# A change to a kernel

A Trainium2 kernel in raw Bass. Each change is traced through the code before it is run; then its result is given, and at the end why.

## The inputs

The reference program's inputs, by name, type and shape:

~~~text
x: float32 [6250, 256]
src: int32 [200000]
dst: int32 [200000]
edge_weight: float32 [200000]
L0_gnn_weight: float32 [256, 256]
L0_gnn_bias: float32 [256]
L0_mix_Wq: float32 [256, 256]
L0_mix_bq: float32 [256]
L0_mix_Wk: float32 [256, 256]
L0_mix_bk: float32 [256]
L0_mix_Wv: float32 [256, 256]
L0_mix_bv: float32 [256]
L0_mix_Wo: float32 [256, 256]
L0_mix_bo: float32 [256]
L0_mix_W1: float32 [256, 1024]
L0_mix_b1: float32 [1024]
L0_mix_W2: float32 [1024, 256]
L0_mix_b2: float32 [256]
L0_mix_ln1_g: float32 [256]
L0_mix_ln1_b: float32 [256]
L0_mix_ln2_g: float32 [256]
L0_mix_ln2_b: float32 [256]
L0_ffn_gamma: float32 [256]
L0_ffn_beta: float32 [256]
L0_ffn_Wr: float32 [256, 8]
L0_ffn_br: float32 [8]
L0_ffn_W1: float32 [8, 256, 512]
L0_ffn_b1: float32 [8, 512]
L0_ffn_W2: float32 [8, 512, 256]
L0_ffn_b2: float32 [8, 256]
~~~

## The kernel

This version passes the check below. Parts that the changes do not touch are left out, as marked.

~~~python
import concourse.bass as bass
# ... lines 2 to 7 stand in the diff
ACT = mybir.ActivationFunctionType
ds = bass.ds
P = 128
N = 6250
NE = 200000
D = 256
KC = D // P
# ... lines 15 to 18 left out
E = 8
H = 512
HC = H // P
EPS = 1e-5
NB = -(-N // P)
LASTN = N - (NB - 1) * P
GB = 4
FULL = NB // GB
# ... lines 27 to 44 left out
def wait(eng, sem, value, passed=None):
    eng.wait_ge(sem, value)
def wait_apart(eng, sem, value, passed):
    eng.wait_ge(sem, value)
    eng.sem_inc(passed, 1)
class Chain:
    def __init__(self, eng, sem, passed=None):
        self.eng, self.sem, self.base, self.off, self.k, self.passed = eng, sem, 0, 0, 0, passed
    def __call__(self, ins, apart=False):
        self.k += 1
        ins.then_inc(self.sem, 1)
        (wait_apart if apart else wait)(self.eng, self.sem, self.off + (self.base + self.k), self.passed)
    def turn(self, i, per):
        self.base, self.off, self.k = self.base + self.k, i * per, 0
    def end_turn(self, per):
        assert self.k == per, (self.k, per)
    def after(self, turns, per):
        self.base, self.off, self.k = self.base + turns * per, 0, 0
def over_groups(eng, chain, per, body):
    if chain is not None:
        chain.turn(0, 0)
    with eng.Fori(0, FULL) as g:
        if chain is not None:
            chain.off, chain.k = g * per, 0
        body(g, GB)
        if chain is not None:
            chain.end_turn(per)
# ... lines 72 to 81 stand in the diff
        def sem(name):
# ... lines 83 to 97 stand in the diff
        base = alloc(early, "base", [P, NB])
# ... lines 99 to 118 left out
        xn = mid[:, 0, :].rearrange("p (t d) -> p t d", t=GB)
# ... lines 120 to 124 left out
        wo_sb = alloc(early, "wo_sb", [P, KC, D])
# ... lines 126 to 132 stand in the diff
        kneg = alloc(early, "kneg", [P, 2, D])
        kphi = alloc(early, "kphi", [P, 2, D])
        vaug = alloc(early, "vaug", [P, 2, KC, P + 4])
        sup_sb = alloc(early, "sup_sb", [P, GB, D])
# ... lines 137 to 153 left out
        h1 = alloc(early, "h1", [P, GB, D])
        tmp = alloc(early, "tmp", [P, GB, D])
# ... lines 156 to 185 stand in the diff
        x_in = sem("x_in")
# ... lines 187 to 219 left out
        sup_read = sem("sup_read")
        sup_stored = sem("sup_stored")
        kvacc_done = sem("kvacc_done")
        kvbd_done = sem("kvbd_done")
        xn2_done = sem("xn2_done")
# ... lines 225 to 241 left out
        var2_done = sem("var2_done")
        std2_done = sem("std2_done")
        mix_done = sem("mix_done")
        tab_in = [sem(f"tab_in{h}") for h in range(2)]
        gathered = [sem(f"gathered{h}") for h in range(2)]
        hot_done = [sem(f"hot_done{h}") for h in range(2)]
# ... lines 248 to 282 stand in the diff
            split = (P - 1) * EC
# ... lines 284 to 288 left out
            sp.dma_start(R[:, 0:NB - 1, :], x[0:(NB - 1) * P, :].rearrange("(t p) d -> p t d", p=P)).then_inc(x_in, 16)
            sp.dma_start(R[0:LASTN, NB - 1, :], x[(NB - 1) * P:N, :]).then_inc(x_in, 16)
# ... lines 291 to 297 stand in the diff
            with nc.allow_non_contiguous_dma(reason="bias columns, a few kilobytes"):
# ... lines 299 to 301 left out
            def stage(it, h):
                col = it * (2 * SH) + h * SH
                sp.dma_start(st_rec[h][:, :, :], rec[:, ds(col, SH), :]).then_inc(staged[h], 16)
                sp.dma_start(st_pos[h][:, :], pos_i[:, ds(col, SH)]).then_inc(staged[h], 16)
# ... lines 306 to 314 left out
            def load_slots(it, h):
                sp.dma_start(st_tab[h][:, :, :], table[:, ds(it * (2 * HT) + h * HT, HT), :]).then_inc(tab_in[h], 16)
# ... lines 317 to 324 left out
            for h in range(2):
# ... lines 326 to 360 stand in the diff
            seq(pool.memset(ones[:, :], 1.0))
            seq(pool.iota(iota_row[:, :], [[1, P]], base=0, channel_multiplier=0, allow_small_or_imprecise_dtypes=True))
            seq(pool.iota(iota_g[:, :], [[1, NG]], base=0, channel_multiplier=0, allow_small_or_imprecise_dtypes=True))
            seq(pool.affine_select(out=ident[:, :], in_=ones[:, :], compare_op=ALU.is_equal, fill=0.0, base=0,
# ... lines 365 to 382 left out
            pool.wait_ge(sup_stored, 16 * (FULL + 1))
# ... lines 384 to 390 left out
            pool.wait_ge(mix_done, FULL + 1)
# ... lines 392 to 398 left out
        def _(pe):
# ... lines 400 to 411 left out
            def transposes(nb, source, banks, done):
                for c in range(KC):
                    for j in range(nb):
                        last = pe.transpose(ps[banks[c]][:, j * P:(j + 1) * P], source[:, j, c * P:(c + 1) * P], ident[:, :])
                last.then_inc(done, 1)
            pe.wait_ge(mixw_in, 16 * MIXW_DMAS)
# ... lines 418 to 449 left out
            def pass2(g, nb):
                T = nb * P
                pe.wait_ge(xn2_done, g + 1)
# ... lines 453 to 501 left out
            with pe.Fori(1, GATHER_STEPS) as it:
# ... lines 503 to 555 stand in the diff
            act.wait_ge(z_ready, 1)
# ... lines 557 to 560 left out
            act.activation(rstd[:, :], mv[:, :, 1], ACT.Sqrt, bias=eps_col[:, 0:1]).then_inc(std_done, 1)
            def copy_transposed(g, nb, wait, to, done):
                T = nb * P
                act.wait_ge(wait, g + 1)
                act.activation(to[:, 0, 0:T], ps[0][:, 0:T], ACT.Copy)
                act.activation(to[:, 1, 0:T], ps[1][:, 0:T], ACT.Copy).then_inc(done, 1)
            def pass1(g, nb):
                copy_transposed(g, nb, tr_done, xnT, trc_done)
                for j in range(nb):
                    n = g * GB + (j + 1)
                    act.wait_ge(kneg_done, n)
                    act.activation(kneg[:, j % 2, :], kneg[:, j % 2, :], ACT.Exp).then_inc(kexp_done, 1)
                    act.wait_ge(sup_done, n)
                    act.activation(sup_sb[:, j, :], ps[4 + j % 2 * 2][:, 0:D], ACT.Copy).then_inc(sup_read, 1)
                act.wait_ge(sup_read, g * GB + nb)
                act.dma_start(support[ds(g * (GB * P), nb * P), :].rearrange("(t p) d -> p t d", p=P),
                              sup_sb[:, 0:nb, :]).then_inc(sup_stored, 16)
                act.wait_ge(sup_stored, g * 16 + 16)
            over_groups(act, None, 0, pass1)
# ... lines 580 to 585 stand in the diff
                act.wait_ge(var1_done, g + 1)
                act.activation(grs[:, 0:nb], gmv[:, 0:nb, 1], ACT.Sqrt, bias=eps_col[:, 0:1]).then_inc(std1_done, 1)
                copy_transposed(g, nb, trh_done, hT, trhc_done)
                for f in range(FC):
# ... lines 590 to 596 stand in the diff
                for c in range(CARRY):
# ... lines 598 to 628 stand in the diff
            ebi, eai, eci = eb[:, :].bitcast(I32), ea[:, :].bitcast(I32), ec[:, :].bitcast(I32)
            seq(dve.memset(ebi[:, TAILE:EC], N))
            seq(dve.memset(eai[:, TAILE:EC], 0))
            dve.memset(ec[:, TAILE:EC], 0.0).then_inc(e_ready, 1)
            dve.memset(R[:, NB - 1, :], 0.0).then_inc(r_ready, 1)
# ... lines 634 to 652 left out
            dve.sem_inc(counts_done, 1)
# ... lines 654 to 659 left out
            dve.sem_inc(gb_done, 1)
# ... lines 661 to 673 left out
            dve.sem_inc(flags_done, 1)
# ... lines 675 to 690 left out
            dve.tensor_tensor(out=pos_i[:, 0:EC], in0=eci, in1=eb[:, :], op=ALU.add).then_inc(pos_done, 1)
# ... lines 692 to 696 left out
            dve.tensor_tensor(out=dest_i[:, :], in0=dest_f[:, :], in1=iota_g[:, :], op=ALU.add).then_inc(dest_done, 1)
# ... lines 698 to 709 left out
            dve.sem_inc(var_done, 1)
            dve.wait_ge(std_done, 1)
            seq(dve.reciprocal(out=rstd[:, :], in_=rstd[:, :]))
            def normalise(g, nb, to, source, dynamic):
                for j in range(nb):
                    n = g * GB + j
                    s = source[:, ds(n, 1), :].rearrange("p a d -> p (a d)") if dynamic else source[:, j, :]
                    last = dve.tensor_scalar(out=to[:, j, :], in0=s, scalar1=mv[:, ds(n, 1), 0:1].rearrange("p a d -> p (a d)"),
                                             scalar2=rstd[:, ds(n, 1)], op0=ALU.subtract, op1=ALU.mult)
                return last
            dve.wait_ge(mixw_in, 16 * MIXW_DMAS)
            def pass1(g, nb):
                normalise(g, nb, xn, R, True).then_inc(xn_done, 1)
                for j in range(nb):
# ... lines 724 to 731 left out
                    dve.tensor_tensor(out=vaug[:, j % 2, :, 0:P], in0=bank[:, D:2 * D].rearrange("p (c e) -> p c e", c=KC),
                                      in1=bkv_b[:, D:2 * D].rearrange("p (c e) -> p c e", c=KC), op=ALU.add).then_inc(kv_read, 1)
                    dve.wait_ge(kexp_done, n)
                    dve.scalar_tensor_tensor(out=kphi[:, j % 2, :], in0=kraw[:, j % 2, :], scalar=0.0, in1=kneg[:, j % 2, :],
                                             op0=ALU.max, op1=ALU.add).then_inc(kphi_done, 1)
# ... lines 737 to 745 left out
            def wide(row, nb):
                return row_b[:, row:row + 1, :].to_broadcast([P, nb, D])
            def layer_norm(nb, t, affine, to, var_ready, std_ready, g, s=stats, m=gmv, r=grs):
                for j in range(nb):
                    last = dve.bn_stats(out=s[:, j, :], in_=t[:, j, :])
                seq(last, apart=True)
                for j in range(nb):
                    last = dve.bn_aggr(out=m[:, j, :], in_=s[:, j, :])
                last.then_inc(var_ready, 1)
                dve.wait_ge(std_ready, g + 1)
                seq(dve.reciprocal(out=r[:, 0:nb], in_=r[:, 0:nb]))
                for j in range(nb):
                    if affine is None:
                        last = dve.tensor_scalar(out=to(j), in0=t[:, j, :], scalar1=m[:, j, 0:1], scalar2=r[:, j:j + 1],
                                                 op0=ALU.subtract, op1=ALU.mult)
                    else:
                        last = dve.scalar_tensor_tensor(out=t[:, j, :], in0=t[:, j, :], scalar=m[:, j, 0:1], in1=affine[0],
                                                        op0=ALU.subtract, op1=ALU.mult)
                if affine is not None:
                    seq(last)
                    for j in range(nb):
                        last = dve.scalar_tensor_tensor(out=to(j), in0=t[:, j, :], scalar=r[:, j:j + 1], in1=affine[1],
                                                        op0=ALU.mult, op1=ALU.add)
                return last
# ... lines 770 to 775 stand in the diff
                                      op0=ALU.add, op1=ALU.min).then_inc(qneg_done, 1)
                    last = dve.tensor_scalar(out=qphi[:, hh, 0:T], in0=ps[2 + hh][:, 0:T], scalar1=bq_col[:, hh:hh + 1], scalar2=0.0,
                                             op0=ALU.add, op1=ALU.max)
# ... lines 779 to 800 left out
                layer_norm(nb, tmp, (row_b[:, 2, :], row_b[:, 3, :]), lambda j: h1[:, j, :], var1_done, std1_done, g).then_inc(h1_done, 1)
                dve.wait_ge(trh_done, g + 1)
                dve.wait_ge(h1_done, g + 1)
                seq(dve.tensor_tensor(out=h1[:, 0:nb, :], in0=h1[:, 0:nb, :], in1=wide(1, nb), op=ALU.add))
                dve.wait_ge(ff2_done, g + 1)
                for q in range(-(-nb // 2)):
                    w = min(2, nb - 2 * q)
# ... lines 808 to 816 stand in the diff
                dve.wait_ge(tab_in[h], it * 16 + 16)
                if wait_free:
                    dve.wait_ge(summed[h], it * HALF_G)
                for k in range(HT):
                    last = dve.tensor_scalar(out=hot[h][:, k, :], in0=iota_row[:, :], scalar1=st_tab[h][:, k, 1:2],
                                             scalar2=st_tab[h][:, k, 2:3], op0=ALU.is_equal, op1=ALU.mult)
                last.then_inc(hot_done[h], 1)
            def carry_on(it, h, wait_stored):
                for q in range(HALF_G):
# ... lines 826 to 829 left out
                    dve.scalar_tensor_tensor(out=carry[:, c, :], in0=carry[:, (c - 1) % CARRY, :],
                                             scalar=keep[:, ds(it * CARRY + c, 1)], in1=ps[c][:, 0:D],
                                             op0=ALU.mult, op1=ALU.add).then_inc(carried, 1)
# ... lines 833 to 841 left out
            step(1, False, True)
# ... lines 843 to 904 stand in the diff
          "L0_mix_b2", "L0_mix_ln1_g", "L0_mix_ln1_b", "L0_mix_ln2_g", "L0_mix_ln2_b", "L0_ffn_gamma", "L0_ffn_beta",
# ... lines 906 to 920 left out
~~~

## The check

Each version is built for the chip and then run in the instruction-level simulator with its race detector on. The run must end, and the outputs must be finite and agree with the reference within bounds. A version can fail by a data race, a semaphore race, a deadlock, NaN or inf, wrong values, a read of memory that it has not written, or a refusal by the build. The simulator fills memory that was never written with NaN and refuses most reads of bytes that still belong to an earlier tile.

## Change 1, to the kernel above

~~~diff
--- before.py
+++ after.py
@@ -2,6 +2,7 @@
 from concourse import mybir
 from contextlib import ExitStack
 F32 = mybir.dt.float32
+F32R = mybir.dt.float32r
 I32 = mybir.dt.int32
 U32 = mybir.dt.uint32
 ALU = mybir.AluOpType
@@ -72,10 +73,31 @@
     if chain is not None:
         chain.after(FULL, per)
     body(FULL, 1)
+LO_CREDIT, GELU_CREDIT, DOWN_CREDIT, READ_CREDIT = 2, 1, 2 * GB, GB
+PREPARE_SEQ = 4 + 2 + 3 + 4 + 4
+def over_pairs(eng, chain, per, body):
+    assert FULL % 2 == 0
+    if chain is not None:
+        chain.turn(0, 0)
+    with eng.Fori(0, FULL // 2 - 1) as i:
+        if chain is not None:
+            chain.off, chain.k = i * per, 0
+        over_pairs.turn = i
+        for k in range(2):
+            body(i * 2 + k, k, GB, GB)
+        if chain is not None:
+            chain.end_turn(per)
+    if chain is not None:
+        chain.after(FULL // 2 - 1, per)
+    body(FULL - 2, 0, GB, GB)
+    body(FULL - 1, 1, GB, 1)
+    body(FULL, 0, 1, 0)
 def program(nc, x, src, dst, edge_weight, gnn_w, gnn_b, Wq, bq, Wk, bk, Wv, bv, Wo, bo,
             W1, b1, W2, b2, ln1_g, ln1_b, ln2_g, ln2_b, gamma, beta, Wr, br, eW1, eb1, eW2, eb2, out):
     support = nc.dram_tensor("support", (NB * P, D), F32).ap()
     slots = nc.dram_tensor("slots", (P * NT + (ECP - EC) * P, 4), F32).ap()
+    xnb = nc.dram_tensor("xnb", (NB * P, D), F32).ap()
+    resid = nc.dram_tensor("resid", (NB * P, D), F32).ap()
     agg = nc.dram_tensor("agg", ((NB + NG) * P, D), F32).ap()
     ctx = ExitStack()
     with ctx:
@@ -83,15 +105,15 @@
             return ctx.enter_context(nc.semaphore(name))
         def alloc(stack, name, shape, dt=F32):
             return stack.enter_context(nc.sbuf_tensor(name, shape, dt))
-        R = alloc(ctx, "R", [P, NB, D])
         ident = alloc(ctx, "ident", [P, P])
         iota_row = alloc(ctx, "iota_row", [P, P])
         ones = alloc(ctx, "ones", [P, P])
         eps_col = alloc(ctx, "eps_col", [P, 1])
-        mv = alloc(ctx, "mv", [P, NB, 2])
-        rstd = alloc(ctx, "rstd", [P, NB])
         ps = [ctx.enter_context(nc.psum_tensor(f"ps{i}", [P, 512], F32)) for i in range(8)]
         early = ExitStack()
+        R = alloc(early, "R", [P, NB, D])
+        mv = alloc(early, "mv", [P, NB, 2])
+        rstd = alloc(early, "rstd", [P, NB])
         rec = alloc(early, "rec", [P, ECP, 4])
         pos_i = alloc(early, "pos_i", [P, ECP], I32)
         cnt = alloc(early, "cnt", [P, NB])
@@ -126,7 +148,7 @@
         w1_sb = alloc(early, "w1_sb", [P, KC, FF])
         w2_sb = alloc(early, "w2_sb", [P, FC, D])
         bkv_b = alloc(early, "bkv_b", [P, 2 * D])
-        row_b = alloc(early, "row_b", [P, 6, D])
+        row_b = alloc(early, "row_b", [P, 7, D])
         bq_col = alloc(early, "bq_col", [P, KC])
         b1_col = alloc(early, "b1_col", [P, FC])
         kraw = alloc(early, "kraw", [P, 2, D])
@@ -156,30 +178,31 @@
         hT = alloc(early, "hT", [P, KC, GB * P])
         early.close()
         late = ExitStack()
-        zT = alloc(late, "zT", [P, NB, KC, P])
-        ew1_sb = alloc(late, "ew1_sb", [P, E, KC, H])
-        ew2_sb = alloc(late, "ew2_sb", [P, E, HC, D])
+        up_w = [alloc(late, f"up_w{k}", [P, E, KC, H], F32R) for k in range(2)]
+        down_w = [alloc(late, f"down_w{k}", [P, E, HC, D], F32R) for k in range(2)]
+        hid = alloc(late, "hid", [P, 2, GB * P])
+        hid_s = [alloc(late, f"hid_s{k}", [P, 2, HC, GB * P], F32R) for k in range(2)]
+        z_s = [alloc(late, f"z_s{k}", [P, 2, KC, GB * P], F32R) for k in range(2)]
+        work = alloc(late, "work", [P, 4, GB * D])
+        y = [work[:, k, :].rearrange("p (t d) -> p t d", d=D) for k in range(2)]
+        ag = work[:, 2, :].rearrange("p (t d) -> p t d", d=D)
+        xb = work[:, 3, :].rearrange("p (t d) -> p t d", d=D)
+        router_f = alloc(late, "router_f", [P, KC, E])
+        router_w = [alloc(late, f"router_w{k}", [P, KC, E], F32R) for k in range(2)]
         eb1_col = alloc(late, "eb1_col", [P, E * HC])
         eb2_sb = alloc(late, "eb2_sb", [E, D])
-        wr_sb = alloc(late, "wr_sb", [P, KC, E])
         br_b = alloc(late, "br_b", [P, E])
-        lrow_b = alloc(late, "lrow_b", [P, 3, D])
-        wfg = alloc(late, "wfg", [P, GB, E])
-        hid = alloc(late, "hid", [P, 2, HC, GB * P])
-        xg = hid[:, 0, 0:2, :].rearrange("p a (t d) -> p (a t) d", d=D)
-        ag = hid[:, 0, 2:4, :].rearrange("p a (t d) -> p (a t) d", d=D)
-        zg = hid[:, 1, 0:2, :].rearrange("p a (t d) -> p (a t) d", d=D)
-        zTg = hid[:, 1, 2:4, :].rearrange("p a (t d) -> p (a t) d", d=KC * P).rearrange("p t (c q) -> p t c q", c=KC)
+        lrow_b = alloc(late, "lrow_b", [P, 2, D])
         lstats = alloc(late, "lstats", [P, GB, 6])
         lmv = alloc(late, "lmv", [P, GB, 2])
         lrs = alloc(late, "lrs", [P, GB])
         logit = alloc(late, "logit", [P, GB, E])
         top = alloc(late, "top", [P, GB, 8])
         topi = alloc(late, "topi", [P, GB, 8], U32)
-        topf = alloc(late, "topf", [P, NB, 2])
-        gw = alloc(late, "gw", [P, NB, 4])
-        wfull = alloc(late, "wfull", [P, NB, E])
-        wtmp = alloc(late, "wtmp", [P, NB, E])
+        topf = alloc(late, "topf", [P, GB, 2])
+        gw = alloc(late, "gw", [P, GB, 4])
+        wfull = [alloc(late, f"wfull{k}", [P, GB, E]) for k in range(2)]
+        wtmp = alloc(late, "wtmp", [P, GB, E])
         wfT = alloc(late, "wfT", [E, GB * P])
         late.close()
         edges_in = sem("edges_in")
@@ -248,35 +271,37 @@
         summed = [sem(f"summed{h}") for h in range(2)]
         carried = sem("carried")
         agg_stored = [sem(f"agg_stored{c}") for c in range(CARRY)]
+        xnb_ready = sem("xnb_ready")
+        xnb_stored = sem("xnb_stored")
+        resid_stored = sem("resid_stored")
         late_in = sem("late_in")
-        ew_in = sem("ew_in")
-        rg_in = sem("rg_in")
-        rx_done = sem("rx_done")
-        varA_done = sem("varA_done")
-        stdA_done = sem("stdA_done")
-        varB_done = sem("varB_done")
-        stdB_done = sem("stdB_done")
+        stage_in = [sem(f"stage_in{k}") for k in range(2)]
+        whi_done = sem("whi_done")
+        wlo_done = sem("wlo_done")
+        group_in = [sem(f"group_in{k}") for k in range(2)]
+        var_t = sem("var_t")
+        std_t = sem("std_t")
         z_done = sem("z_done")
-        trz_done = sem("trz_done")
-        trzc_done = sem("trzc_done")
+        zt_done = sem("zt_done")
+        zhi_done = sem("zhi_done")
+        zlo_done = sem("zlo_done")
         logit_done = sem("logit_done")
-        logit_read = sem("logit_read")
         gap_done = sem("gap_done")
-        gexp_done = sem("gexp_done")
+        exp_done = sem("exp_done")
         wfull_done = sem("wfull_done")
-        wfg_done = sem("wfg_done")
         wft_done = sem("wft_done")
         wftc_done = sem("wftc_done")
         bias_done = sem("bias_done")
         bias_read = sem("bias_read")
         up_done = sem("up_done")
         gelu_done = sem("gelu_done")
+        hi_done = sem("hi_done")
+        lo_done = sem("lo_done")
         down_done = sem("down_done")
         down_read = sem("down_read")
-        y_done = sem("y_done")
-        out_stored = sem("out_stored")
-        MIXW_DMAS = 17
-        LATE_DMAS = 7
+        out_stored = [sem(f"out_stored{k}") for k in range(2)]
+        MIXW_DMAS = 18
+        LATE_DMAS = 6
         block = ctx.enter_context(nc.Block())
         @block.sync
         def _(sp):
@@ -291,7 +316,7 @@
             for w, a in ((wg_sb[:, :, :], gnn_w), (wkv_sb[:, :, 0:D], Wk), (wkv_sb[:, :, D:2 * D], Wv),
                          (wq_sb[:, :, :], Wq), (wo_sb[:, :, :], Wo), (w1_sb[:, :, :], W1), (w2_sb[:, :, :], W2)):
                 sp.dma_start(w, a.rearrange("(c p) n -> p c n", p=P)).then_inc(mixw_in, 16)
-            for n, a in enumerate((bo, b2, ln1_g, ln1_b, ln2_g, ln2_b)):
+            for n, a in enumerate((bo, b2, ln1_g, ln1_b, ln2_g, ln2_b, gnn_b)):
                 sp.dma_start(row_b[:, n, :], a.partition_broadcast(P)).then_inc(mixw_in, 16)
             sp.dma_start(bkv_b[:, 0:D], bk.partition_broadcast(P)).then_inc(mixw_in, 16)
             sp.dma_start(bkv_b[:, D:2 * D], bv.partition_broadcast(P)).then_inc(mixw_in, 16)
@@ -326,35 +351,55 @@
                 sp.wait_ge(gathered[h], GATHER_STEPS * 16 * HT)
             for c in range(CARRY):
                 sp.wait_ge(agg_stored[c], NG // CARRY * 16)
-            for n, a in enumerate((gnn_b, gamma, beta)):
+            for k in range(2):
+                sp.wait_ge(resid_stored, 16 * (FULL + 1))
+                sp.wait_ge(xnb_stored, 16 * (FULL + 1))
+            for n, a in enumerate((gamma, beta)):
                 sp.dma_start(lrow_b[:, n, :], a.partition_broadcast(P)).then_inc(late_in, 16)
             sp.dma_start(br_b[:, :], br.partition_broadcast(P)).then_inc(late_in, 16)
             sp.dma_start(eb2_sb[:, :], eb2).then_inc(late_in, 16)
-            sp.dma_start(wr_sb[:, :, :], Wr.rearrange("(c p) n -> p c n", p=P)).then_inc(late_in, 16)
+            sp.dma_start(router_f[:, :, :], Wr.rearrange("(c p) n -> p c n", p=P)).then_inc(late_in, 16)
             with nc.allow_non_contiguous_dma(reason="bias columns, a few kilobytes"):
                 sp.dma_start(eb1_col[:, :], eb1.rearrange("e (c p) -> p (e c)", p=P)).then_inc(late_in, 16)
-            def load_group(g, nb):
-                row = g * (GB * P)
+            for e in range(E):
+                if e >= 2:
+                    sp.wait_ge(wlo_done, 2 * (e - 1))
+                sp.dma_start(work[:, 2 * (e % 2), :].rearrange("p (c n) -> p c n", c=KC),
+                             eW1[e, :, :].rearrange("(c p) n -> p c n", p=P)).then_inc(stage_in[e % 2], 16)
+                sp.dma_start(work[:, 2 * (e % 2) + 1, :].rearrange("p (c n) -> p c n", c=HC),
+                             eW2[e, :, :].rearrange("(c p) n -> p c n", p=P)).then_inc(stage_in[e % 2], 16)
+            sp.wait_ge(wlo_done, 2 * E + 1)
+            def store_group(g, k, nb):
+                sp.wait_ge(down_read, g * (E * GB) + (E * nb + READ_CREDIT))
                 if nb == GB:
-                    sp.dma_start(xg[:, :, :], x[ds(row, GB * P), :].rearrange("(t p) d -> p t d", p=P)).then_inc(rg_in, 16)
+                    sp.dma_start(out[ds(g * (GB * P), GB * P), :].rearrange("(t p) d -> p t d", p=P),
+                                 y[k]).then_inc(out_stored[k], 16)
                 else:
-                    sp.dma_start(xg[0:LASTN, 0, :], x[row:N, :]).then_inc(rg_in, 16)
-                sp.dma_start(ag[:, 0:nb, :], agg[ds(row, nb * P), :].rearrange("(t p) d -> p t d", p=P)).then_inc(rg_in, 16)
-            load_group(0, GB)
-            sp.dma_start(ew1_sb[:, :, :, :], eW1.rearrange("e (c p) n -> p e c n", p=P)).then_inc(ew_in, 16)
-            sp.dma_start(ew2_sb[:, :, :, :], eW2.rearrange("e (c p) n -> p e c n", p=P)).then_inc(ew_in, 16)
-            with sp.Fori(1, FULL) as g:
-                sp.wait_ge(rx_done, g)
-                load_group(g, GB)
-            sp.wait_ge(rx_done, FULL)
-            load_group(FULL, 1)
-            with sp.Fori(0, FULL) as g:
-                sp.wait_ge(y_done, g + 1)
-                sp.dma_start(out[ds(g * (GB * P), GB * P), :].rearrange("(t p) d -> p t d", p=P),
-                             R[:, ds(g * GB, GB), :]).then_inc(out_stored, 16)
-            sp.wait_ge(y_done, FULL + 1)
-            sp.dma_start(out[FULL * GB * P:N, :], R[0:LASTN, NB - 1, :]).then_inc(out_stored, 16)
-            sp.wait_ge(out_stored, 16 * (FULL + 1))
+                    sp.dma_start(out[g * (GB * P):N, :], y[k][0:LASTN, 0, :]).then_inc(out_stored[k], 16)
+            def load_group(n, k, nb, before):
+                row = n * (GB * P)
+                if before:
+                    sp.wait_ge(zt_done, n * KC)
+                for to, a in ((ag, agg), (xb, xnb)):
+                    sp.dma_start(to[:, 0:nb, :], a[ds(row, nb * P), :].rearrange("(t p) d -> p t d", p=P)).then_inc(group_in[k], 16)
+                if before == 2:
+                    sp.wait_ge(out_stored[k], (n // 2 if isinstance(n, int) else before_pairs[0]) * 16)
+                sp.dma_start(y[k][:, 0:nb, :], resid[ds(row, nb * P), :].rearrange("(t p) d -> p t d", p=P)).then_inc(group_in[k], 16)
+            before_pairs = [0]
+            load_group(0, 0, GB, 0)
+            load_group(1, 1, GB, 1)
+            store_group(0, 0, GB)
+            with sp.Fori(1, FULL // 2) as i:
+                before_pairs[0] = i
+                load_group(i * 2, 0, GB, 2)
+                store_group(i * 2 - 1, 1, GB)
+                load_group(i * 2 + 1, 1, GB, 2)
+                store_group(i * 2, 0, GB)
+            load_group(FULL, 0, 1, 2)
+            store_group(FULL - 1, 1, GB)
+            store_group(FULL, 0, 1)
+            sp.wait_ge(out_stored[0], 16 * (FULL // 2 + 1))
+            sp.wait_ge(out_stored[1], 16 * (FULL // 2))
         @block.gpsimd
         def _(pool):
             seq = Chain(pool, pool_seq)
@@ -503,53 +548,80 @@
                 for h in range(2):
                     sum_half(it, h, True)
             pe.wait_ge(late_in, 16 * LATE_DMAS)
-            def route(g, nb):
-                pe.wait_ge(z_done, g + 1)
-                transposes(nb, zg, (2, 3), trz_done)
-                pe.wait_ge(trzc_done, g + 1)
+            def split_product(to, a, b, first=True, last=True):
+                for n, (s, m) in enumerate(((0, 0), (0, 1), (1, 0))):
+                    ins = pe.matmul(to, lhsT=a(s), rhs=b(m), start=(first and n == 0), stop=(last and n == 2))
+                return ins
+            def prepare(slot, n, k, nb):
+                if slot in (2, 3):
+                    c = slot - 2
+                    pe.wait_ge(z_done, n + 1)
+                    if c:
+                        pe.wait_ge(zlo_done, n * KC + 1)
+                    for j in range(nb):
+                        last = pe.transpose(ps[3][:, j * P:(j + 1) * P], ag[:, j, c * P:(c + 1) * P], ident[:, :])
+                    last.then_inc(zt_done, 1)
+                if slot == 4:
+                    pe.wait_ge(zlo_done, n * KC + KC)
+                    pe.wait_ge(wlo_done, 2 * E + 1)
+                    for j in range(nb):
+                        for c in range(KC):
+                            last = split_product(ps[3][:, j * E:(j + 1) * E], lambda s: z_s[s][:, k, c, j * P:(j + 1) * P],
+                                                 lambda m: router_w[m][:, c, :], c == 0, c == KC - 1)
+                    last.then_inc(logit_done, 1)
+                if slot == 6:
+                    pe.wait_ge(wfull_done, n + 1)
+                    for j in range(nb):
+                        last = pe.transpose(ps[3][0:E, j * P:(j + 1) * P], wfull[k][:, j, :], ident[:, :])
+                    last.then_inc(wft_done, 1)
+                if slot in (7, 8):
+                    h = slot - 7
+                    if h == 0:
+                        pe.wait_ge(wftc_done, n + 1)
+                    else:
+                        pe.wait_ge(bias_read, n * 2 + 1)
+                    for j in range(2 * h, min(nb, 2 * h + 2)):
+                        last = pe.matmul(ps[3][:, (j % 2) * D:(j % 2 + 1) * D], lhsT=wfT[:, j * P:(j + 1) * P],
+                                         rhs=eb2_sb[:, :], start=True, stop=True)
+                    if nb > 2 * h:
+                        last.then_inc(bias_done, 1)
+            def up(g, e, k, nb):
+                T = nb * P
+                for f in range(HC):
+                    c = e * HC + f
+                    if f == 0:
+                        pe.wait_ge(gelu_done, g * (E * HC) + (c + GELU_CREDIT))
+                    if f == 3:
+                        pe.wait_ge(gelu_done, g * (E * HC) + (c - 2 + GELU_CREDIT))
+                    for kc in range(KC):
+                        last = split_product(ps[f % 3][:, 0:T], lambda s: up_w[s][:, e, kc, f * P:(f + 1) * P],
+                                             lambda m: z_s[m][:, k, kc, 0:T], kc == 0, kc == KC - 1)
+                    last.then_inc(up_done, 1)
+            def down(g, e, nb):
+                pe.wait_ge(lo_done, g * (E * HC) + (e * HC + HC + LO_CREDIT))
                 for j in range(nb):
-                    for c in range(KC):
-                        last = pe.matmul(ps[4][:, j * E:(j + 1) * E], lhsT=zTg[:, j, c, :], rhs=wr_sb[:, c, :],
-                                         start=(c == 0), stop=(c == KC - 1))
-                last.then_inc(logit_done, 1)
-            over_groups(pe, None, 0, route)
-            pe.wait_ge(wfull_done, 1)
-            pe.wait_ge(ew_in, 32)
-            def experts(g, nb):
-                T = nb * P
-                pe.wait_ge(wfg_done, g + 1)
-                for j in range(nb):
-                    last = pe.transpose(ps[0][0:E, j * P:(j + 1) * P], wfg[:, j, :], ident[:, :])
-                last.then_inc(wft_done, 1)
-                pe.wait_ge(wftc_done, g + 1)
-                for j in range(nb):
-                    last = pe.matmul(ps[4 + j][:, 0:D], lhsT=wfT[:, j * P:(j + 1) * P], rhs=eb2_sb[:, :], start=True, stop=True)
-                last.then_inc(bias_done, 1)
-                def up(e):
+                    read = (e - 1) * nb + j + 1 if e else j + 1 - GB
+                    pe.wait_ge(down_read, g * (E * GB) + (read + READ_CREDIT))
                     for f in range(HC):
-                        if e:
-                            pe.wait_ge(gelu_done, g * (E * HC) + ((e - 1) * HC + f + 1))
-                        for c in range(KC):
-                            last = pe.matmul(ps[f][:, 0:T], lhsT=ew1_sb[:, e, c, f * P:(f + 1) * P],
-                                             rhs=zT[:, ds(g * GB, nb), c, :], start=(c == 0), stop=(c == KC - 1))
-                        last.then_inc(up_done, 1)
-                def down(e):
-                    pe.wait_ge(gelu_done, g * (E * HC) + (e + 1) * HC)
-                    for j in range(nb):
-                        if e == 0:
-                            pe.wait_ge(bias_read, g * GB + (j + 1))
-                        else:
-                            pe.wait_ge(down_read, g * (E * GB) + ((e - 1) * nb + j + 1))
-                        for f in range(HC):
-                            last = pe.matmul(ps[4 + j][:, 0:D], lhsT=hid[:, e % 2, f, j * P:(j + 1) * P],
-                                             rhs=ew2_sb[:, e, f, :], start=(f == 0), stop=(f == HC - 1))
-                        last.then_inc(down_done, 1)
-                up(0)
+                        last = split_product(ps[4 + j][:, 0:D], lambda s: hid_s[s][:, e % 2, f, j * P:(j + 1) * P],
+                                             lambda m: down_w[m][:, e, f, :], f == 0, f == HC - 1)
+                    last.then_inc(down_done, 1)
+            def group(g, k, nb, nb_next):
                 for e in range(E):
                     if e + 1 < E:
-                        up(e + 1)
-                    down(e)
-            over_groups(pe, None, 0, experts)
+                        up(g, e + 1, k, nb)
+                    elif nb_next:
+                        up(g + 1, 0, 1 - k, nb_next)
+                    down(g, e, nb)
+                    if e == 0:
+                        prepare(8, g, k, nb)
+                    if nb_next:
+                        prepare(e, g + 1, 1 - k, nb_next)
+            for slot in range(8):
+                prepare(slot, 0, 0, GB)
+            pe.wait_ge(wlo_done, 2 * E + 1)
+            up(0, 0, 0, GB)
+            over_pairs(pe, None, 0, group)
         @block.scalar
         def _(act):
             seq = Chain(act, act_seq)
@@ -580,6 +652,8 @@
             def pass2(g, nb):
                 T = nb * P
                 copy_transposed(g, nb, tr2_done, xnT, trc2_done)
+                act.wait_ge(xnb_ready, g + 1)
+                act.dma_start(xnb[ds(g * (GB * P), T), :].rearrange("(t p) d -> p t d", p=P), sup_sb[:, 0:nb, :]).then_inc(xnb_stored, 16)
                 for hh in range(KC):
                     act.wait_ge(qneg_done, g * KC + (hh + 1))
                     act.activation(qneg[:, hh, 0:T], qneg[:, hh, 0:T], ACT.Exp).then_inc(qexp_done, 1)
@@ -590,7 +664,11 @@
                     act.wait_ge(ff1_done, g * FC + (f + 1))
                     act.activation(uT[:, f, 0:T], ps[4 + f % 2][:, 0:T], ACT.Relu, bias=b1_col[:, f:f + 1]).then_inc(relu_done, 1)
                 act.wait_ge(var2_done, g + 1)
+                act.wait_ge(xnb_stored, g * 16 + 16)
                 act.activation(grs[:, 0:nb], gmv[:, 0:nb, 1], ACT.Sqrt, bias=eps_col[:, 0:1]).then_inc(std2_done, 1)
+                act.wait_ge(mix_done, g + 1)
+                act.dma_start(resid[ds(g * (GB * P), T), :].rearrange("(t p) d -> p t d", p=P), h1[:, 0:nb, :]).then_inc(resid_stored, 16)
+                act.wait_ge(resid_stored, g * 16 + 16)
             over_groups(act, None, 0, pass2)
             act.wait_ge(dest_done, 1)
             with act.Fori(0, GATHER_STEPS) as it:
@@ -598,31 +676,53 @@
                     where = act.value_load(dest_i[0:1, ds(it * CARRY + c, 1)], min_val=0, max_val=NB + NG - 1)
                     act.wait_ge(carried, it * CARRY + (c + 1))
                     act.dma_start(agg[ds(where * P, P), :], carry[:, c, :]).then_inc(agg_stored[c], 16)
-            def route(g, nb):
-                act.wait_ge(varA_done, g + 1)
-                act.activation(lrs[:, 0:nb], lmv[:, 0:nb, 1], ACT.Sqrt, bias=eps_col[:, 0:1]).then_inc(stdA_done, 1)
-                act.wait_ge(varB_done, g + 1)
-                act.activation(lrs[:, 0:nb], lmv[:, 0:nb, 1], ACT.Sqrt, bias=eps_col[:, 0:1]).then_inc(stdB_done, 1)
-                act.wait_ge(trz_done, g + 1)
-                for c in range(KC):
-                    ins = act.activation(zT[:, ds(g * GB, nb), c, :], ps[2 + c][:, 0:nb * P].rearrange("p (t q) -> p t q", q=P), ACT.Copy)
-                    last = act.activation(zTg[:, 0:nb, c, :], ps[2 + c][:, 0:nb * P].rearrange("p (t q) -> p t q", q=P), ACT.Copy)
-                last.then_inc(trzc_done, 1)
-            over_groups(act, None, 0, route)
-            act.wait_ge(gap_done, 1)
-            act.activation(gw[:, :, 1], gw[:, :, 0], ACT.Exp).then_inc(gexp_done, 1)
-            def experts(g, nb):
+            act.wait_ge(late_in, 16 * LATE_DMAS)
+            act.activation(router_w[0][:, :, :], router_f[:, :, :], ACT.Copy).then_inc(whi_done, 1)
+            for e in range(E):
+                act.wait_ge(stage_in[e % 2], 32 * (e // 2 + 1))
+                for n, w in enumerate((up_w, down_w)):
+                    act.activation(w[0][:, e, :, :].rearrange("p c n -> p (c n)"), work[:, 2 * (e % 2) + n, :],
+                                   ACT.Copy).then_inc(whi_done, 1)
+            def prepare(slot, n, k, nb):
                 T = nb * P
-                act.wait_ge(wft_done, g + 1)
-                act.activation(wfT[:, 0:T], ps[0][0:E, 0:T], ACT.Copy).then_inc(wftc_done, 1)
+                if slot == 0:
+                    act.wait_ge(var_t, n + 1)
+                    act.activation(lrs[:, 0:nb], lrs[:, 0:nb], ACT.Sqrt).then_inc(std_t, 1)
+                if slot in (2, 3):
+                    c = slot - 2
+                    act.wait_ge(zt_done, n * KC + (c + 1))
+                    act.activation(z_s[0][:, k, c, 0:T], ps[3][:, 0:T], ACT.Copy).then_inc(zhi_done, 1)
+                if slot == 5:
+                    act.wait_ge(gap_done, n + 1)
+                    act.activation(gw[:, 0:nb, 1], gw[:, 0:nb, 0], ACT.Exp).then_inc(exp_done, 1)
+                if slot == 6:
+                    act.wait_ge(wft_done, n + 1)
+                    act.activation(wfT[:, 0:T], ps[3][0:E, 0:T], ACT.Copy).then_inc(wftc_done, 1)
+            def hidden(g, e, nb):
+                T = nb * P
+                for f in range(HC):
+                    n = e * HC + f + 1
+                    act.wait_ge(up_done, g * (E * HC) + n)
+                    act.wait_ge(lo_done, g * (E * HC) + (n - 2 + LO_CREDIT))
+                    act.activation(hid[:, f % 2, 0:T], ps[f % 3][:, 0:T], ACT.Gelu,
+                                   bias=eb1_col[:, e * HC + f:e * HC + f + 1]).then_inc(gelu_done, 1)
+                    if f == 0:
+                        used = (e - 1) * nb if e >= 2 else (e - 1) * GB
+                        act.wait_ge(down_done, g * (E * GB) + (used + DOWN_CREDIT))
+                    act.wait_ge(gelu_done, g * (E * HC) + (n + GELU_CREDIT))
+                    act.activation(hid_s[0][:, e % 2, f, 0:T], hid[:, f % 2, 0:T], ACT.Copy).then_inc(hi_done, 1)
+            def group(g, k, nb, nb_next):
                 for e in range(E):
-                    for f in range(HC):
-                        act.wait_ge(up_done, g * (E * HC) + (e * HC + f + 1))
-                        if f == 0 and e >= 2:
-                            act.wait_ge(down_done, g * (E * GB) + (e - 1) * nb)
-                        act.activation(hid[:, e % 2, f, 0:T], ps[f][:, 0:T], ACT.Gelu,
-                                       bias=eb1_col[:, e * HC + f:e * HC + f + 1]).then_inc(gelu_done, 1)
-            over_groups(act, None, 0, experts)
+                    if e + 1 < E:
+                        hidden(g, e + 1, nb)
+                    elif nb_next:
+                        hidden(g + 1, 0, nb_next)
+                    if nb_next:
+                        prepare(e, g + 1, 1 - k, nb_next)
+            for slot in range(8):
+                prepare(slot, 0, 0, GB)
+            hidden(0, 0, GB)
+            over_pairs(act, None, 0, group)
         @block.vector
         def _(dve):
             seq = Chain(dve, dve_seq, dve_passed)
@@ -770,6 +870,8 @@
             def pass2(g, nb):
                 T = nb * P
                 normalise(g, nb, xn, R, True).then_inc(xn2_done, 1)
+                dve.wait_ge(xn2_done, g + 1)
+                dve.tensor_tensor(out=sup_sb[:, 0:nb, :], in0=xn[:, 0:nb, :], in1=wide(6, nb), op=ALU.add).then_inc(xnb_ready, 1)
                 dve.wait_ge(q_done, g + 1)
                 for hh in range(KC):
                     dve.tensor_scalar(out=qneg[:, hh, 0:T], in0=ps[2 + hh][:, 0:T], scalar1=bq_col[:, hh:hh + 1], scalar2=0.0,
@@ -808,9 +910,9 @@
                     last = dve.tensor_tensor(out=tmp[:, 2 * q:2 * q + w, :], in0=h1[:, 2 * q:2 * q + w, :],
                                              in1=ps[6 + q][:, 0:w * D].rearrange("p (t d) -> p t d", d=D), op=ALU.add)
                 seq(last)
-                layer_norm(nb, tmp, (row_b[:, 4, :], row_b[:, 5, :]),
-                           lambda j: R[:, ds(g * GB + j, 1), :].rearrange("p a d -> p (a d)"), var2_done, std2_done, g).then_inc(mix_done, 1)
-            PASS2_SEQ = 13
+                seq(layer_norm(nb, tmp, (row_b[:, 4, :], row_b[:, 5, :]), lambda j: tmp[:, j, :], var2_done, std2_done, g))
+                dve.tensor_tensor(out=h1[:, 0:nb, :], in0=tmp[:, 0:nb, :], in1=R[:, ds(g * GB, nb), :], op=ALU.add).then_inc(mix_done, 1)
+            PASS2_SEQ = 14
             over_groups(dve, seq, PASS2_SEQ, pass2)
             dve.wait_ge(mix_done, FULL + 1)
             def select(it, h, wait_free):
@@ -843,62 +945,113 @@
             with dve.Fori(2, GATHER_STEPS) as it:
                 step(it, True, True)
             carry_on(GATHER_STEPS - 1, 1, True)
-            dve.wait_ge(late_in, 16 * LATE_DMAS)
-            def route(g, nb):
-                dve.wait_ge(rg_in, g * 32 + 32)
-                seq(normalise(g, nb, zg, xg, False))
-                seq(dve.tensor_tensor(out=ag[:, 0:nb, :], in0=ag[:, 0:nb, :], in1=zg[:, 0:nb, :], op=ALU.add))
-                seq(dve.tensor_tensor(out=ag[:, 0:nb, :], in0=ag[:, 0:nb, :], in1=lrow_b[:, 0:1, :].to_broadcast([P, nb, D]), op=ALU.add))
-                seq(dve.scalar_tensor_tensor(out=ag[:, 0:nb, :], in0=ag[:, 0:nb, :], scalar=0.0, in1=xg[:, 0:nb, :],
-                                             op0=ALU.max, op1=ALU.add))
-                seq(dve.tensor_tensor(out=R[:, ds(g * GB, nb), :], in0=R[:, ds(g * GB, nb), :], in1=ag[:, 0:nb, :], op=ALU.add))
-                dve.sem_inc(rx_done, 1)
-                seq(dve.tensor_copy(out=zg[:, 0:nb, :], in_=R[:, ds(g * GB, nb), :]))
-                seq(layer_norm(nb, zg, None, lambda j: zg[:, j, :], varA_done, stdA_done, g, lstats, lmv, lrs))
-                layer_norm(nb, zg, (lrow_b[:, 1, :], lrow_b[:, 2, :]), lambda j: zg[:, j, :], varB_done, stdB_done, g,
-                           lstats, lmv, lrs).then_inc(z_done, 1)
-                dve.wait_ge(logit_done, g + 1)
-                seq(dve.tensor_tensor(out=logit[:, 0:nb, :], in0=ps[4][:, 0:nb * E].rearrange("p (t e) -> p t e", e=E),
-                                      in1=br_b[:, None, :].to_broadcast([P, nb, E]), op=ALU.add), apart=True)
+            dve.sem_inc(lo_done, LO_CREDIT)
+            dve.sem_inc(gelu_done, GELU_CREDIT)
+            dve.sem_inc(down_done, DOWN_CREDIT)
+            dve.sem_inc(down_read, READ_CREDIT)
+            dve.wait_ge(whi_done, 1)
+            dve.tensor_tensor(out=router_w[1][:, :, :], in0=router_f[:, :, :], in1=router_w[0][:, :, :].bitcast(F32),
+                              op=ALU.subtract).then_inc(wlo_done, 1)
+            for e in range(E):
+                for n, w in enumerate((up_w, down_w)):
+                    dve.wait_ge(whi_done, 2 * e + n + 2)
+                    dve.tensor_tensor(out=w[1][:, e, :, :].rearrange("p c n -> p (c n)"), in0=work[:, 2 * (e % 2) + n, :],
+                                      in1=w[0][:, e, :, :].rearrange("p c n -> p (c n)").bitcast(F32),
+                                      op=ALU.subtract).then_inc(wlo_done, 1)
+            def prepare(slot, n, k, nb, pair):
+                T = nb * P
+                if slot == 0:
+                    dve.wait_ge(group_in[k], pair * 48 + 48)
+                    seq(dve.tensor_tensor(out=xb[:, 0:nb, :], in0=ag[:, 0:nb, :], in1=xb[:, 0:nb, :], op=ALU.add))
+                    seq(dve.scalar_tensor_tensor(out=y[k][:, 0:nb, :], in0=xb[:, 0:nb, :], scalar=0.0, in1=y[k][:, 0:nb, :],
+                                                 op0=ALU.max, op1=ALU.add))
+                    for j in range(nb):
+                        last = dve.bn_stats(out=lstats[:, j, :], in_=y[k][:, j, :])
+                    seq(last, apart=True)
+                    for j in range(nb):
+                        last = dve.bn_aggr(out=lmv[:, j, :], in_=lstats[:, j, :])
+                    seq(last)
+                    dve.tensor_scalar(out=lrs[:, 0:nb], in0=lmv[:, 0:nb, 1], scalar1=1.0 + EPS, scalar2=EPS * EPS,
+                                      op0=ALU.mult, op1=ALU.add).then_inc(var_t, 1)
+                if slot == 1:
+                    dve.wait_ge(std_t, n + 1)
+                    seq(dve.reciprocal(out=lrs[:, 0:nb], in_=lrs[:, 0:nb]))
+                    for j in range(nb):
+                        last = dve.scalar_tensor_tensor(out=ag[:, j, :], in0=y[k][:, j, :], scalar=lmv[:, j, 0:1],
+                                                        in1=lrow_b[:, 0, :], op0=ALU.subtract, op1=ALU.mult)
+                    seq(last)
+                    for j in range(nb):
+                        last = dve.scalar_tensor_tensor(out=ag[:, j, :], in0=ag[:, j, :], scalar=lrs[:, j:j + 1],
+                                                        in1=lrow_b[:, 1, :], op0=ALU.mult, op1=ALU.add)
+                    last.then_inc(z_done, 1)
+                if slot in (2, 3):
+                    c = slot - 2
+                    dve.wait_ge(zhi_done, n * KC + (c + 1))
+                    dve.tensor_tensor(out=z_s[1][:, k, c, 0:T], in0=ps[3][:, 0:T], in1=z_s[0][:, k, c, 0:T].bitcast(F32),
+                                      op=ALU.subtract).then_inc(zlo_done, 1)
+                if slot == 4:
+                    dve.wait_ge(logit_done, n + 1)
+                    seq(dve.tensor_tensor(out=logit[:, 0:nb, :], in0=ps[3][:, 0:nb * E].rearrange("p (t e) -> p t e", e=E),
+                                          in1=br_b[:, None, :].to_broadcast([P, nb, E]), op=ALU.add), apart=True)
+                    for j in range(nb):
+                        last = dve.max(out=top[:, j, :], in_=logit[:, j, :])
+                    seq(last, apart=True)
+                    for j in range(nb):
+                        last = dve.max_index(out=topi[:, j, :], in_max=top[:, j, :], in_values=logit[:, j, :])
+                    seq(last)
+                    dve.tensor_tensor(out=gw[:, 0:nb, 0], in0=top[:, 0:nb, 1], in1=top[:, 0:nb, 0], op=ALU.subtract).then_inc(gap_done, 1)
+                if slot == 5:
+                    seq(dve.tensor_copy(out=topf[:, 0:nb, :], in_=topi[:, 0:nb, 0:2]))
+                    dve.wait_ge(exp_done, n + 1)
+                    seq(dve.tensor_scalar(out=gw[:, 0:nb, 2], in0=gw[:, 0:nb, 1], scalar1=1.0, scalar2=None, op0=ALU.add))
+                    seq(dve.reciprocal(out=gw[:, 0:nb, 2], in_=gw[:, 0:nb, 2]))
+                    seq(dve.tensor_tensor(out=gw[:, 0:nb, 3], in0=gw[:, 0:nb, 1], in1=gw[:, 0:nb, 2], op=ALU.mult))
+                    for m, to in enumerate((wfull[k], wtmp)):
+                        seq(dve.tensor_tensor(out=to[:, 0:nb, :], in0=iota_row[:, None, 0:E].to_broadcast([P, nb, E]),
+                                              in1=topf[:, 0:nb, m:m + 1].to_broadcast([P, nb, E]), op=ALU.is_equal))
+                        seq(dve.tensor_tensor(out=to[:, 0:nb, :], in0=to[:, 0:nb, :],
+                                              in1=gw[:, 0:nb, 2 + m:3 + m].to_broadcast([P, nb, E]), op=ALU.mult))
+                    dve.tensor_tensor(out=wfull[k][:, 0:nb, :], in0=wfull[k][:, 0:nb, :], in1=wtmp[:, 0:nb, :],
+                                      op=ALU.add).then_inc(wfull_done, 1)
+                    dve.wait_ge(wfull_done, n + 1)
+                if slot in (7, 8):
+                    h = slot - 7
+                    if nb > 2 * h:
+                        w = min(2, nb - 2 * h)
+                        dve.wait_ge(bias_done, n * 2 + (h + 1))
+                        dve.tensor_tensor(out=y[k][:, 2 * h:2 * h + w, :], in0=y[k][:, 2 * h:2 * h + w, :],
+                                          in1=ps[3][:, 0:w * D].rearrange("p (t d) -> p t d", d=D), op=ALU.add).then_inc(bias_read, 1)
+                        dve.wait_ge(bias_read, n * 2 + (h + 1))
+            def low_parts(g, e, nb):
+                for f in range(HC):
+                    dve.wait_ge(hi_done, g * (E * HC) + (e * HC + f + 1))
+                    dve.tensor_tensor(out=hid_s[1][:, e % 2, f, 0:nb * P], in0=hid[:, f % 2, 0:nb * P],
+                                      in1=hid_s[0][:, e % 2, f, 0:nb * P].bitcast(F32), op=ALU.subtract).then_inc(lo_done, 1)
+            def add_expert(g, e, k, nb):
                 for j in range(nb):
-                    seq(dve.max(out=top[:, j, :], in_=logit[:, j, :]), apart=True)
-                    seq(dve.max_index(out=topi[:, j, :], in_max=top[:, j, :], in_values=logit[:, j, :]), apart=True)
-                seq(dve.tensor_tensor(out=gw[:, ds(g * GB, nb), 0], in0=top[:, 0:nb, 1], in1=top[:, 0:nb, 0], op=ALU.subtract))
-                seq(dve.tensor_copy(out=topf[:, ds(g * GB, nb), :], in_=topi[:, 0:nb, 0:2]))
-            over_groups(dve, seq, 6 + 2 + 1 + 3 + 1 + 2 * GB + 2, route)
-            dve.sem_inc(gap_done, 1)
-            dve.wait_ge(gexp_done, 1)
-            seq(dve.tensor_scalar(out=gw[:, :, 2], in0=gw[:, :, 1], scalar1=1.0, scalar2=None, op0=ALU.add))
-            seq(dve.reciprocal(out=gw[:, :, 2], in_=gw[:, :, 2]))
-            seq(dve.tensor_tensor(out=gw[:, :, 3], in0=gw[:, :, 1], in1=gw[:, :, 2], op=ALU.mult))
-            def spread(to, k):
-                seq(dve.tensor_tensor(out=to[:, :, :], in0=iota_row[:, None, 0:E].to_broadcast([P, NB, E]),
-                                      in1=topf[:, :, k:k + 1].to_broadcast([P, NB, E]), op=ALU.is_equal))
-                seq(dve.tensor_tensor(out=to[:, :, :], in0=to[:, :, :], in1=gw[:, :, 2 + k:3 + k].to_broadcast([P, NB, E]), op=ALU.mult))
-            spread(wfull, 0)
-            spread(wtmp, 1)
-            dve.tensor_tensor(out=wfull[:, :, :], in0=wfull[:, :, :], in1=wtmp[:, :, :], op=ALU.add).then_inc(wfull_done, 1)
-            dve.wait_ge(wfull_done, 1)
-            def experts(g, nb):
-                def block_of(a, j):
-                    return a[:, ds(g * GB + j, 1), :].rearrange("p a d -> p (a d)")
-                dve.tensor_copy(out=wfg[:, 0:nb, :], in_=wfull[:, ds(g * GB, nb), :]).then_inc(wfg_done, 1)
-                dve.wait_ge(bias_done, g + 1)
-                for j in range(nb):
-                    dve.tensor_tensor(out=block_of(R, j), in0=block_of(R, j), in1=ps[4 + j][:, 0:D], op=ALU.add).then_inc(bias_read, 1)
-                dve.wait_ge(bias_read, g * GB + nb)
+                    n = e * nb + j + 1
+                    dve.wait_ge(down_done, g * (E * GB) + (n + DOWN_CREDIT))
+                    if e:
+                        dve.wait_ge(down_read, g * (E * GB) + (n - nb + READ_CREDIT))
+                    dve.scalar_tensor_tensor(out=y[k][:, j, :], in0=ps[4 + j][:, 0:D], scalar=wfull[k][:, j, e:e + 1],
+                                             in1=y[k][:, j, :], op0=ALU.mult, op1=ALU.add).then_inc(down_read, 1)
+            def group(g, k, nb, nb_next):
+                pair = g // 2 if isinstance(g, int) else over_pairs.turn
                 for e in range(E):
-                    for j in range(nb):
-                        n = g * (E * GB) + (e * nb + j + 1)
-                        dve.wait_ge(down_done, n)
-                        if e:
-                            dve.wait_ge(down_read, n - nb)
-                        dve.scalar_tensor_tensor(out=block_of(R, j), in0=ps[4 + j][:, 0:D],
-                                                 scalar=wfull[:, ds(g * GB + j, 1), e:e + 1].rearrange("p a e -> p (a e)"),
-                                                 in1=block_of(R, j), op0=ALU.mult, op1=ALU.add).then_inc(down_read, 1)
-                dve.wait_ge(down_read, g * (E * GB) + E * nb)
-                dve.sem_inc(y_done, 1)
-            over_groups(dve, None, 0, experts)
+                    if e + 1 < E:
+                        low_parts(g, e + 1, nb)
+                    elif nb_next:
+                        low_parts(g + 1, 0, nb_next)
+                    add_expert(g, e, k, nb)
+                    if e == 0:
+                        dve.wait_ge(down_read, g * (E * GB) + (nb + READ_CREDIT))
+                        prepare(8, g, k, nb, pair)
+                    if nb_next:
+                        prepare(e, g + 1, 1 - k, nb_next, pair + k)
+            for slot in range(8):
+                prepare(slot, 0, 0, GB, 0)
+            low_parts(0, 0, GB)
+            over_pairs(dve, seq, 2 * PREPARE_SEQ, group)
 _OUT = ("out", (N, D))
 _NAMES = ["x", "src", "dst", "edge_weight", "L0_gnn_weight", "L0_gnn_bias", "L0_mix_Wq", "L0_mix_bq", "L0_mix_Wk",
           "L0_mix_bk", "L0_mix_Wv", "L0_mix_bv", "L0_mix_Wo", "L0_mix_bo", "L0_mix_W1", "L0_mix_b1", "L0_mix_W2",
~~~

### Trace

1. Hunks in order.
 - Constants: `F32R`, the credits, `PREPARE_SEQ = 17`, `over_pairs`, and DRAM tensors `xnb` and `resid`.
 - Allocation: `R`, `mv`, `rstd` move to `early`; `row_b` gets 7 rows; the `late` set becomes `up_w`, `down_w`, `hid`, `hid_s`, `z_s`, `work` (y0, y1, ag, xb) and small tiles.
 - Semaphores: new late set; `MIXW_DMAS` 18, `LATE_DMAS` 6.
 - SP: waits for the early stores, weight staging through `work`, then `load_group`/`store_group`.
 - PE: `split_product`, `prepare` on ps[3], `up` on ps[0..2], `down` on ps[4..7].
 - ACT: `xnb` and `resid` stores in `pass2`, high parts of the weights, `prepare`, `hidden`.
 - DVE: `sup_sb` written in `pass2`, `mix_done` now on `h1`, credits, low parts of the weights, `prepare`, `add_expert`.

2. Does the late set fit? Bytes per partition: `up_w` 65536, `down_w` 65536, `hid` 4096, `hid_s` 32768, `z_s` 16384, `work` 16384, together 200704. The small tiles: router 192, `eb1_col` 128, `eb2_sb` 1024, `br_b` 32, `lrow_b` 2048, stats tiles 144, logit/top/topi 384, topf/gw 96, wfull/wtmp 384, `wfT` 2048, together 6480. The visible `ctx` tiles add 1540. The sum is 208724. The Trainium skill's SBUF page gives about 208 KiB usable, so about 4,100 remain before any padding. The early set loses nothing in total and gains 1024 for `row_b`; its full sum cannot be formed.

3. DMA counts. `mixw_in` gains one row (`gnn_b`), 17 to 18. `late_in`: two rows, `br`, `eb2`, `Wr`, `eb1`, which is 6. Both match.

4. Chain counts. `pass2` adds one `seq` around the final `layer_norm`, 13 to 14. `prepare`: slot 0 has 4 (xb, y, stats, aggr), slot 1 has 2, slot 4 has 3, slot 5 has 1 + 3 + 4 = 8. The sum is 17 and a pair has 34, as passed to `over_pairs`.

5. `pass2` reuse of `h1` and `sup_sb`. The next group writes `h1` after `std1_done`, which ACT gives only after `act.wait_ge(resid_stored, g * 16 + 16)` of the previous group. `sup_sb` is rewritten after DVE passed `std2_done`, which follows ACT's `xnb_stored` wait. At the first trip, is the last `support` store from `sup_sb`, or ACT's last copy into it, ordered before DVE's new write? The printed DVE lines wait only on `xn2_done`, its own semaphore. The lines between `pass1` and `wide` are left out, so this stays open.

6. Late buffers over early bytes. SP waits `gathered`, all `agg_stored`, `resid_stored` and `xnb_stored` before its first late DMA. All `agg_stored` implies all `carried`, hence the finished reads of `ps`, `carry` and `keep`. ACT writes `router_w[0]` after `late_in`, and DVE after `whi_done`. Ordered.

7. Weight staging. Expert e uses `work[:, 2 * (e % 2), :]` for eW1 and `work[:, 2 * (e % 2) + 1, :]` for eW2. ACT copies high parts with `whi_done`: router 1, e0 up 2, e0 down 3. DVE reads the same staging for the low parts: router gives `wlo_done` 1, e0 up gives 2, e0 down gives 3, e1 up 4, e1 down 5. In general expert e is finished at 2e + 3.

8. When does SP refill? `if e >= 2: sp.wait_ge(wlo_done, 2 * (e - 1))`. At e = 2 the value is 2. Slots 0 and 1 of `work` must be free of expert 0, which needs 3. At 2, DVE has finished the router part and the up part of expert 0. The first refill, into `work[0]`, is safe. The second refill writes `work[1]`, which the instruction `in0=work[:, 2 * (e % 2) + n, :]` with e = 0, n = 1 still has to read, or is reading.

9. Is there another line that orders it? Between the two refills SP has no wait. DVE's down read follows `dve.wait_ge(whi_done, 3)`, an ACT event that SP never waits for. `stage_in[0]` is an increment by SP's DMAs and orders ACT after them, not SP's refill after the reads. ACT's read of `work[1]` for `down_w[0]` is likewise not ordered: count 2 of `wlo_done` needs only `whi_done` 2, so ACT may still be reading `work[1]` for its third increment. The conflict stands.

10. Middle and last trips: e = 3 waits for 4, expert 1 needs 5; e = 7 waits for 12, expert 5 needs 2·5 + 3 = 13. Every refill is one short. The closing `sp.wait_ge(wlo_done, 2 * E + 1)` counts the router's increment, and so 17 is complete; the refill wait does not count it.

11. Would the wait at e = 2 hang? No; DVE reaches 2 with the router's and expert 0's data, which SP loads before this wait. A wrong read would need the DMA's bytes to land before DVE's read is over, so values may even be right. The absence of ordering does not depend on that.

12. Remaining places. Group loads: `load_group(n)` waits `zt_done` at n·2, after the readers of `ag` and `xb`; `y[k]` is refilled after `out_stored[k]`. `group_in` receives 48 per turn and DVE waits for the full 48. Up banks: f = 0 waits for all earlier Gelus, and f = 3 waits for c − 2, which covers bank 0's f = 0. `hid_s` halves: e = 1 waits g·32 + 8, all downs of the previous group; e = 0 waits 4 fewer, expert 6 done. ps[3]: slot 8 is read by DVE before it makes the next group's `z_done`. The credits are given by DVE before its `wlo_done` increments, and PE waits for 17 of those first. No cycle shows.

13. Operand rules: matmul operands are F32R on both sides, their writers are ACT and DVE outputs declared F32R, and DVE reads them as F32 by `bitcast`. Each two-input DVE operation reads at most one tensor from PSUM (`ps[3]` or `ps[4 + j]`). Nothing printed gives a refusal.

14. Weighing. The staging refill is unordered with the reads of `work[1]` on every schedule, at e = 2, before any expert output exists. A possible earlier one (`sup_sb`, step 5) would be of the same kind. Wrong values would only be its consequence. The forecast is a data race, on `work[1]` between SP's eW2 DMA and the high and low splits of expert 0's down weights.

Verdict before the run: it fails with a data race (chance of passing: 5 in 100).

### Result

The version failed with a data race.

~~~text
RaceCondition: Single-core race (core 0)
WRITE(sup_sb) without proper synchronization with prior op READ(sup_sb) that updates sup_stored to 208, but this WRITE only waited on sup_stored >= 192. The prior op is SDMA packets on HWDGE queue of Activation (qActDynamicHW) engines 0,1,2,3,4,5,6,7,8,9,10,11,12,13,14,15 (#28 on engine 0).
Prior Instruction I-4108 : ACT DMACopy wait:S[sup_read]>=49 out=[dt.float32@support_set+1572864:[[256, 128], [1, 256]]] in=[dt.float32@sup_sb_set:[[1024, 128], [1, 256]]] queue=qActDynamicHW mode=Copy oob_is_err=True cce_op=AluOpType.bypass single_packet=False ant_dge_precooked=True  update:S[sup_stored]+=16
Current Instruction I-5867 : DVE TensorTensor wait:S[xn2_done]>=R[DVE_tmp_5864] out=[dt.float32@sup_sb_set:[[1024, 128], [1, 1024]]] in=[dt.float32@mid_set:[[2048, 128], [1, 1024]], dt.float32@row_b_set+1536:[[1792, 128], [0, 4], [1, 256]]] op=AluOpType.add  update:S[xnb_ready]++1
~~~

## Trying a fix

The message sets DVE's new write of `sup_sb` in `pass2` against ACT's last `support` store from it, with `sup_read` 49 and `support` offset 1572864, which is 6144 rows of 256. This is group 12. Its DMA brings `sup_stored` to 16 · 13 = 208, while the DVE write is ordered only after 192, the first twelve stores. ACT waits for 208, but DVE's `xn2_done` wait carries nothing from that. The added `tensor_tensor` set this off; step 5 left the question open. DVE needs the full count once, before the `pass2` loop; later groups are ordered through `xnb_stored` and `std2_done`. The same kind of early reuse stands at the staging refill of steps 8 to 10: expert e - 2 ends at `wlo_done` 2(e - 2) + 3 = 2(e - 1) + 1, one above the wait.

~~~diff
--- before.py
+++ after.py
@@ -364,5 +364,5 @@
             for e in range(E):
                 if e >= 2:
-                    sp.wait_ge(wlo_done, 2 * (e - 1))
+                    sp.wait_ge(wlo_done, 2 * (e - 1) + 1)
                 sp.dma_start(work[:, 2 * (e % 2), :].rearrange("p (c n) -> p c n", c=KC),
                              eW1[e, :, :].rearrange("(c p) n -> p c n", p=P)).then_inc(stage_in[e % 2], 16)
@@ -914,4 +914,5 @@
                 dve.tensor_tensor(out=h1[:, 0:nb, :], in0=tmp[:, 0:nb, :], in1=R[:, ds(g * GB, nb), :], op=ALU.add).then_inc(mix_done, 1)
             PASS2_SEQ = 14
+            dve.wait_ge(sup_stored, 16 * (FULL + 1))
             over_groups(dve, seq, PASS2_SEQ, pass2)
             dve.wait_ge(mix_done, FULL + 1)
~~~

The count 208 is the last value of `sup_stored`, and no later work of DVE is needed to reach it, so the wait closes the race without a cycle. The refill at e = 2 now waits for 3 and at e = 7 for 13, both reached from tiles already staged. No chain count and no space changes. What remains is the long late part, which the first fault hid: bank reuse, credits and the numeric bounds of the split products. Chance of passing: 76 in 100.

The patched version passed the check.

The run confirms that the patched program is free of reported faults, not which hunk was needed: no run tested the refill wait alone, and the patched version was not run on a chip. The patch cures the fault. It also holds DVE's first `pass2` `normalise`, which does not touch `sup_sb`, until the last store lands. Placing the `sup_sb` write after `dve.wait_ge(q_done, g + 1)` would likely do too, through ACT's `trc2_done`, but rests on left-out lines.

## Why change 1 failed

The rule comes from the message and from the Trainium skill's DMA page: only the full completion increment shows that a transfer is finished. A wait on ACT orders ACT; DVE has it only through a later signal that DVE waits for. Before the change no printed line had DVE write `sup_sb`. A chip is exposed too: a late store would put `xnb` values into `support` block 48 (not run).

The trace in hindsight. The outcome was reached by another cause: step 14's "The forecast is a data race, on `work[1]`" names the wrong pair. Step 5 asked exactly the right question and left it open because of left-out lines; the result settles it. The `work[1]` fault of steps 8 to 10 holds when recounted, but no message reported it, as the run stopped earlier, and the patched version mends both places at once. Step 5's `h1` ordering also leans on left-out lines of `pass2`. Step 13's "matmul operands are F32R on both sides" is too wide: it holds for `split_product`, while the bias matmul in slots 7 and 8 takes `wfT` and `eb2_sb`, both F32, and `eb2_sb` is written by a DMA; the outcome does not rest on it.

To carry over. When a change makes a second engine write a buffer that an earlier phase stores by DMA, check that its write is ordered after the last store's full completion count, by its own wait or by waiting for a signal that another engine gives after such a wait. The issuing engine's wait alone does not order the second engine.
